# A change to a kernel

A Trainium2 kernel in raw Bass. Each change is traced through the code before it is run; then its result is given, and at the end why.

## The inputs

From the reference program:

~~~python
kernel_name = 'mk_conv_attn_hybrid_d2_conv_nhwc128_r4_824e5c'
~~~

The reference program's inputs, by name, type and shape:

~~~text
x: float32 [16, 16, 16, 32]
L0_conv_w_qkv: float32 [32, 384]
L0_conv_w_out: float32 [128, 32]
L0_conv_b_out: float32 [32]
L0_conv_g_ln: float32 [32]
L0_conv_b_ln: float32 [32]
L1_attn_Wq: float32 [32, 32]
L1_attn_Wk: float32 [32, 32]
L1_attn_Wv: float32 [32, 32]
L1_ffn_W: float32 [32, 32]
L1_ffn_V: float32 [32, 32]
L1_ffn_gamma: float32 [32]
L1_ffn_beta: float32 [32]
~~~

## The kernel

This version passes the check below. Parts that the changes do not touch are left out, as marked.

~~~python
from contextlib import ExitStack
import numpy as np
import concourse.bass as bass
from concourse import mybir
ALU = mybir.AluOpType
ACT = mybir.ActivationFunctionType
F32 = mybir.dt.float32
BF16 = mybir.dt.bfloat16
I32 = mybir.dt.int32
AX_X = mybir.AxisListType.X
P = 128
def conv_attn_rnn(nc, x, w_qkv, w_out, b_out, g_ln, b_ln, w_q, w_k, w_v, w_ffn, v_ffn, gamma, beta, out):
    B, HH, WW, C = x.shape
    T = HH * WW
    G = P // C
    R = B // G
    HALVES = T // P
    HEADS = w_out.shape[0] // C
    TW = HALVES * P
    RC = G * HALVES * C
    ATTN_SCALE = float(C) ** -0.5
    MASKED = -1e30
    EPS = 1e-5
    assert (P, G, R, HALVES, HEADS) == (128, 4, 4, 2, 4)
    STRIDE = 8
    CHUNKS = T // STRIDE
    WARM = 12
    LEAD = -(-WARM // STRIDE)
    STEPS = WARM + STRIDE
    AGREE = 2.0 ** -20
    EARLY = (4, 1, 1)
    with ExitStack() as ctx:
        def sb(name, shape, dt=F32):
            return ctx.enter_context(nc.sbuf_tensor(name, shape, dt))
        def sem(name):
            return ctx.enter_context(nc.semaphore(name))
        bank = [ctx.enter_context(nc.psum_tensor(f"bank{i}", [P, 512], F32)) for i in range(8)]
# ... lines 38 to 76 left out
        gn_rs = sb("gn_rs", [P, R])
        xnT = sb("xnT", [P, R, TW])
        xnT_b = sb("xnT_b", [P, R, TW], BF16)
        xn1 = sb("xn1", [P, R, HALVES, G, C + 1])
        xb = sb("xb", [P, R, G * HALVES, C])
# ... lines 82 to 100 left out
        tn = sb("tn", [P, 2, R, HALVES, G, C])
        tnT = sb("tnT", [P, R, TW])
        tnT_b = sb("tnT_b", [P, R, TW], BF16)
        uT = sb("uT", [P, R, TW])
        uT_b = sb("uT_b", [P, R, TW], BF16)
        v1 = sb("v1", [P, R, HALVES, G, 2 * C])
        smax_b = sb("smax_b", [P, R, HALVES, G], BF16)
        sshift = sb("sshift", [P, R, P], BF16)
        probsT = eqk[:, :, :, 0:3 * P]
        pvT = z4[:].rearrange("p r k c -> p r (k c)")[:, :, 0:2 * TW].rearrange("p r (b t) -> p r b t", b=2)
        psum_r = sb("psum_r", [P, R, G * HALVES])
        attn = sb("attn", [P, R, G * HALVES, C])
        t2 = sb("t2", [P, R, G * HALVES, C])
        tn2T = sb("tn2T", [P, R, TW])
        wxT = sb("wxT", [P, R, TW])
        bn_stats = sb("bn_stats", [P, R, 6])
        bn_mv = sb("bn_mv", [P, 2])
# ... lines 118 to 164 left out
        s_out = sem("s_out")
        s_z4 = sem("s_z4")
        s_z = sem("s_z")
        s_t1 = sem("s_t1")
# ... lines 169 to 174 left out
        s_tnT = sem("s_tnT")
        s_tnTb = sem("s_tnTb")
        s_u = sem("s_u")
        s_uT = sem("s_uT")
        s_uTb = sem("s_uTb")
        s_v1 = sem("s_v1")
        s_maxB = sem("s_maxB")
        s_redB = sem("s_redB")
        s_negB = sem("s_negB")
        s_shB = sem("s_shB")
        s_st = sem("s_st")
        s_expB = sem("s_expB")
        s_pv = sem("s_pv")
        s_pvT = sem("s_pvT")
        s_pvk = sem("s_pvk")
        s_attn = sem("s_attn")
# ... lines 191 to 195 left out
        s_bnp = sem("s_bnp")
        s_bnve = sem("s_bnve")
        s_bnrs = sem("s_bnrs")
        s_wxn = sem("s_wxn")
        s_zero = sem("s_zero")
        s_pre = sem("s_pre")
        s_y = sem("s_y")
        s_yT = sem("s_yT")
        s_fin = sem("s_fin")
        s_stored = sem("s_stored")
        s_worst = sem("s_worst")
        s_votes = sem("s_votes")
        s_flag = sem("s_flag")
        s_mm = sem("s_mm")
        s_state = sem("s_state")
        s_kept = sem("s_kept")
        def batches(dram, r, h):
            rows = dram.rearrange("(g r) (h q) w c -> r h (q w) g c", g=G, h=HALVES)
            return rows[r, h]
        def place(s):
            at = (s - WARM) // STRIDE
            return (s - WARM) % STRIDE, at, max(0, -at)
        def step_by_step(engine):
            engine.wait_ge(s_flag, 1)
            return engine.If(engine.value_load(again[0:1, 0:1], min_val=0, max_val=P) > 0)
        xbank = [bank[4], bank[5], bank[6], bank[5]]
        assert R == 4
        def neg_banks(r):
            return (bank[7], bank[7]) if r == 0 else (bank[5], bank[5])
        block = ctx.enter_context(nc.Block())
        @block.sync
        def _(sp):
            def load(r):
                for h in range(HALVES):
                    sp.dma_start(x_tok[:, r, h], batches(x, r, h)).then_inc(s_x[r], 16)
            load(0)
            sp.dma_start(w_raw[:, 0:3 * P], w_qkv).then_inc(s_wraw, 16)
            load(1)
            load(2)
            sp.dma_start(wout_sb[:], w_out).then_inc(s_wout, 16)
            sp.dma_start(brow[C:C + 1, :], b_out.rearrange("(a c) -> a c", a=1)).then_inc(s_wout, 16)
            load(3)
            sp.dma_start(gln_bc[:], g_ln.partition_broadcast(P)).then_inc(s_lnp, 16)
            sp.dma_start(bln_bc[:], b_ln.partition_broadcast(P)).then_inc(s_lnp, 16)
            for n, w in enumerate((w_q, w_k, w_v, w_ffn, v_ffn)):
                sp.dma_start(w_raw[:, 3 * P + n * C:3 * P + (n + 1) * C], w).then_inc(s_wsmall, 16)
            for n, w in enumerate((gamma, beta)):
                at = 3 * P + 5 * C + n
                sp.dma_start(w_raw[:, at:at + 1], w.rearrange("(c a) -> c a", a=1)).then_inc(s_wsmall, 16)
            def store(time):
                for r in range(R):
                    sp.wait_ge(s_fin, time * R + r + 1)
                    for h in range(HALVES):
                        sp.dma_start(batches(out, r, h), out_tok[:, r, h]).then_inc(s_stored, 16)
            store(0)
# ... lines 251 to 255 left out
        def _(pool):
            count = [0]
            def link(ins):
                count[0] += 1
                ins.then_inc(s_pool, 1)
                pool.wait_ge(s_pool, count[0])
            def select(t, op, fill, base, pattern, mult=1):
                return pool.affine_select(out=t, in_=t, compare_op=op, fill=fill, base=base,
                                          pattern=pattern, channel_multiplier=mult)
# ... lines 265 to 270 left out
            def gn(r):
                pool.wait_ge(s_gnve, r + 1)
                pool.tensor_tensor(gn_rs[:, r:r + 1], gn_ve[:, r:r + 1], halfneg[:, 0:1], ALU.pow).then_inc(s_gnrs, 1)
            def gn_cast(r):
                pool.wait_ge(s_xnT, r + 1)
                pool.tensor_copy(xnT_b[:, r], xnT[:, r]).then_inc(s_xnTb, 1)
# ... lines 277 to 300 left out
            link(pool.memset(groupavg[:], 0.0))
            for g in range(G - 1):
                link(select(groupavg[:], ALU.not_equal, 1.0 / G, -C * g, [[0, G], [-1, C]]))
            select(groupavg[:], ALU.not_equal, 1.0 / G, -C * (G - 1), [[0, G], [-1, C]]).then_inc(s_const, 1)
            def heads(r):
                pool.wait_ge(s_z4, G * (r + 1))
                link(pool.tensor_tensor(z4[:, r, :, 0:2 * C], z4[:, r, :, 0:2 * C], z4[:, r, :, 2 * C:4 * C], ALU.add))
                pool.tensor_tensor(z[:, r], z4[:, r, :, 0:C], z4[:, r, :, C:2 * C], ALU.add).then_inc(s_z, 1)
                pool.wait_ge(s_z, r + 1)
                link(pool.tensor_tensor(zg[:, r], z[:, r], gln_bc[:, None, :].broadcast_to([P, 8, C]), ALU.mult))
            def power(n, r):
                pool.wait_ge(s_ve[n], r + 1)
                pool.tensor_tensor(ln_rs[:, n, r], ln_ve[:, n, r], halfneg[:], ALU.pow).then_inc(s_rs[n], 1)
                if n == 0:
                    pool.wait_ge(s_rs[0], r + 1)
                    link(pool.tensor_tensor(zg[:, r], zg[:, r],
                                            ln_rs[:, 0, r][:, :, None].broadcast_to([P, G * HALVES, C]), ALU.mult))
                    pool.tensor_tensor(t1[:, r], zg[:, r], xb[:, r], ALU.add).then_inc(s_t1, 1)
            heads(0)
            pool.wait_ge(s_xb, R)
            power(0, 0)
            heads(1)
            power(1, 0)
            power(0, 1)
            heads(2)
            power(1, 1)
            power(0, 2)
            power(1, 2)
            heads(3)
            power(0, 3)
            power(1, 3)
            for r in range(R):
                power(2, r)
            pool.wait_ge(s_bnve, 1)
            pool.tensor_tensor(bn_sc[:, 1:2], bn_sc[:, 0:1], halfneg[:, 0:1], ALU.pow).then_inc(s_bnrs, 1)
            pool.memset(state[:, :, 0:STRIDE - 1], 0.0).then_inc(s_kept, 1)
            with step_by_step(pool):
                with pool.Fori(0, CHUNKS) as j:
                    pool.wait_ge(s_state, (j + 1) * STRIDE + 1)
                    pool.tensor_copy(ys[:, :, bass.ds(j, 1), :], state[:, :, None, :]).then_inc(s_kept, 1)
        @block.scalar
        def _(act):
            def evac(dst, src, ready, n, done):
                act.wait_ge(ready, n)
                act.copy(dst, src).then_inc(done, 1)
            evac(wqkv4[:], bank[0][:, 0:3 * P], s_rep, 1, s_wqkv4)
            def xn1_out(r):
                evac(xn1[:, r, :, :, 0:C], xbank[r][:, 0:256].rearrange("p (h g c) -> p h g c", h=2, g=G),
                     s_xnk, r + 1, s_xn1)
            def exp_a(r):
                for g in range(G):
                    act.wait_ge(s_qk, r * G + g + 1)
                    act.activation(eqk[:, r, g], bank[g][:], ACT.Exp).then_inc(s_expA, 1)
            def square(n, src, r):
                act.wait_ge(s_sqin[n], r + 1)
                act.activation(sq[:, n, r], src[:, r], ACT.Square).then_inc(s_sq[n], 1)
            def square_z(r):
                act.wait_ge(s_z, r + 1)
                act.activation(sq[:, 0, r], z[:, r], ACT.Square).then_inc(s_sq[0], 1)
            def gram_out(r):
                evac(gram[:, r], bank[4][0:C + 1, :], s_gram, r + 1, s_gramS)
            def project(r):
                evac(tnT[:, r], bank[5][:, 0:TW], s_T, r + 1, s_tnT)
                evac(tnT_b[:, r], bank[5][:, 0:TW], s_T, r + 1, s_tnTb)
                evac(uT[:, r], bank[6][:, 0:TW], s_u, r + 1, s_uT)
                evac(uT_b[:, r], bank[6][:, 0:TW], s_u, r + 1, s_uTb)
                evac(v1[:, r, :, :, 0:C], bank[6][:, 256:512].rearrange("p (h g c) -> p h g c", h=2, g=G),
                     s_u, r + 1, s_v1)
            def values_out(r):
                evac(pvT[:, r], bank[7][:].rearrange("p (b t) -> p b t", b=2), s_pv, 2 * (r + 1), s_pvT)
            def exp_b(r):
                for g in range(G):
                    act.wait_ge(s_st, r * G + g + 1)
                    act.activation(probsT[:, r, g], bank[g][:, 0:3 * P], ACT.Exp).then_inc(s_expB, 1)
            def finish(r):
                evac(tn2T[:, r], bank[4][:, 0:TW], s_T2, r + 1, s_tn2T)
                evac(wxT[:, r], bank[4][:, 0:TW], s_wx, r + 1, s_wxS)
            def square_1(r):
                square(1, tc[:, 0], r)
            def square_2(r):
                square(2, tc[:, 1], r)
            for r in range(3):
                xn1_out(r)
            exp_a(0)
            xn1_out(3)
            gram_out(0)
            evac(small4[:], bank[7][:, 0:5 * C + 2], s_rep, 2, s_small4)
            for r in range(1, R):
                exp_a(r)
                if r >= 2:
                    square_z(r - 2)
                if r == R - 1:
                    project(0)
                    square_1(1)
                gram_out(r)
                if r == 2:
                    square_1(0)
            square_z(2)
            exp_b(0)
            project(1)
            square_1(2)
            project(2)
            square_z(3)
            exp_b(1)
            square_1(3)
            values_out(0)
            project(3)
            square_2(0)
            exp_b(2)
            values_out(1)
            finish(0)
            square_2(1)
            exp_b(3)
            values_out(2)
            finish(1)
            square_2(2)
            values_out(3)
            finish(2)
            square_2(3)
            act.activation(table_in[:], halfneg[:, 0:1], ACT.Sigmoid)
            finish(3)
            for s in range(STEPS):
                m, at, j0 = place(s)
                dst = warm[:, s, :, j0:] if s < WARM else ys[:, :, :, s - WARM]
                if s == 0:
                    act.wait_ge(s_rows, 2)
                    act.wait_ge(s_wxn, 1)
                    src = wxn[:, m, :, 0:CHUNKS - j0]
                else:
                    act.wait_ge(s_pre, s)
                    src = bank[s % 2][:, 0:R * CHUNKS].rearrange("p (r j) -> p r j", r=R)[:, :, j0:]
                act.activation(dst, src, ACT.Sigmoid).then_inc(s_y, 1)
            with step_by_step(act):
                with act.Fori(0, CHUNKS) as j:
                    act.wait_ge(s_kept, j + 1)
                    for m in range(STRIDE):
                        act.wait_ge(s_mm, j * STRIDE + (m + 1))
                        act.activation(state[:, :, m], bank[m % 4][:, 0:R], ACT.Sigmoid).then_inc(s_state, 1)
        @block.vector
        def _(dve):
            count = [0]
            def link(ins):
                count[0] += 1
                ins.then_inc(s_dve, 1)
                dve.wait_ge(s_dve, count[0])
            dve.memset(qshift[:], 0.0)
            dve.memset(kshift[:], 0.0)
            dve.memset(sshift[:], 0.0)
# ... lines 449 to 455 left out
            def gn_stats_of(r):
                dve.wait_ge(s_xT, r + 1)
                link(dve.bn_stats(gn_stats[:, r], xbank[r][:, 0:TW]))
                link(dve.bn_aggr(gn_mv[:, r], gn_stats[:, r]))
                dve.tensor_scalar(gn_ve[:, r:r + 1], gn_mv[:, r, 1:2], EPS, None, ALU.add).then_inc(s_gnve, 1)
            def gn_apply(r):
                dve.wait_ge(s_gnrs, r + 1)
                dve.tensor_scalar(xnT[:, r], xbank[r][:, 0:TW], gn_mv[:, r, 0:1], gn_rs[:, r:r + 1],
                                  ALU.subtract, ALU.mult).then_inc(s_xnT, 1)
            def weights_1():
# ... lines 466 to 479 left out
            def weights_2():
                dve.wait_ge(s_wpe, 1)
                dve.tensor_copy(wv_t[:], bank[7][:, 0:C]).then_inc(s_wev, 1)
            def weights_3():
                dve.wait_ge(s_wpe, 2)
                dve.tensor_copy(proj[0:C, 0:P], bank[7][0:C, 0:P]).then_inc(s_wev, 1)
            def weights_4():
                dve.wait_ge(s_small4, 1)
                dve.tensor_tensor(small_bd[:], small4[:, 0:5 * C].rearrange("p (n c) -> p n c", n=5)[:, :, None, :]
                                  .broadcast_to([P, 5, G, C]), blockmask[:, None].broadcast_to([P, 5, G, C]),
                                  ALU.mult).then_inc(s_wprep, 1)
            def weights_5():
                dve.wait_ge(s_wpe, 3)
                dve.tensor_scalar(score_bd[:], bank[7][:, 0:P], ATTN_SCALE, None, ALU.mult)
                dve.tensor_copy(wvT_bd[:], bank[7][:, P:2 * P])
                dve.tensor_copy(wT_bd[:], bank[7][:, 2 * P:3 * P])
                dve.tensor_copy(vT_bd[:], bank[7][:, 3 * P:4 * P]).then_inc(s_wev, 1)
                dve.memset(v1[:, :, :, :, C + 1:], 0.0)
                dve.memset(v1[:, :, :, :, C:C + 1], 1.0)
                dve.memset(warm[:, :, :, 0:LEAD], 0.0).then_inc(s_rows, 1)
            def max_a(r):
                for g in range(G):
                    dve.wait_ge(s_maxA, r * G + g + 1)
                    dve.tensor_reduce(qmax_b[:, r, :, g, :],
                                      bank[g][:, 0:256].rearrange("p (h e d) -> p h e d", h=2, d=C), AX_X, ALU.max)
                    dve.tensor_reduce(kmax_b[:, r, g:g + 1], bank[g][:, 256:512], AX_X, ALU.max).then_inc(s_redA, 1)
            def shift_a(r):
                dve.wait_ge(s_negA, r + 1)
                dve.tensor_copy(qshift[0:32, r], neg_banks(r)[0][0:32, 384:])
                dve.tensor_copy(kshift[0:G, r], neg_banks(r)[1][0:G, 256:384]).then_inc(s_shA, 1)
            def contexts(r):
                m = [bank[5 + half][:, 0:272].rearrange("p (g n) -> p g n", g=2) for half in range(2)]
                for half in range(2):
                    dve.wait_ge(s_ctx, 2 * r + half + 1)
                    ins = dve.reciprocal(ksum_r[:, r, 2 * half:2 * half + 2], m[half][:, :, P])
                link(ins)
                for g in range(G):
                    ins = dve.scalar_tensor_tensor(
                        out=ctxo[:, r, g, 0:P], in0=m[g // 2][:, g % 2, 0:P], scalar=ksum_r[:, r, g:g + 1],
                        in1=blockmask[:].rearrange("p h c -> p (h c)"), op0=ALU.mult, op1=ALU.mult)
                    if g % 2:
                        ins.then_inc(s_ctxS, 1)
            def heads(r, gs):
                for g in gs:
                    dve.wait_ge(s_out, r * G + g + 1)
                    o = bank[(7, 4)[g % 2]][:, 0:264].rearrange("p (h n) -> p h n", h=2)
                    rq = qsum_r[:, r, g].rearrange("p (h e) -> p h e", h=2)
                    link(dve.reciprocal(rq, o[:, :, P:P + HEADS]))
                    dve.tensor_tensor(z4[:, r].rearrange("p (h g) (e c) -> p g h e c", h=2, e=HEADS)[:, g],
                                      o[:, :, 0:P].rearrange("p h (e c) -> p h e c", e=HEADS),
                                      rq[:, :, :, None].broadcast_to([P, 2, HEADS, C]), ALU.mult).then_inc(s_z4, 1)
            def bc(t):
                return t[:, :, None].broadcast_to([P, G * HALVES, C])
            def variance(n, r):
                dve.wait_ge(s_sq[n], r + 1)
                link(dve.tensor_reduce(ln_sum[:, n, r], sq[:, n, r], AX_X, ALU.add))
                dve.tensor_scalar(ln_ve[:, n, r], ln_sum[:, n, r], 1.0 / C, EPS, ALU.mult, ALU.add).then_inc(s_ve[n], 1)
            def center(n, src, r):
                link(dve.tensor_reduce(ln_mean[:, n, r], src[:, r], AX_X, ALU.add))
                link(dve.tensor_scalar(ln_mean[:, n, r], ln_mean[:, n, r], 1.0 / C, None, ALU.mult))
                dve.tensor_tensor(tc[:, n - 1, r], src[:, r], bc(ln_mean[:, n, r]), ALU.subtract).then_inc(s_sqin[n], 1)
            def normalize(n, r):
                dve.wait_ge(s_rs[n], r + 1)
                dve.tensor_tensor(tn[:, n - 1, r].rearrange("p h g c -> p (h g) c"), tc[:, n - 1, r],
                                  bc(ln_rs[:, n, r]), ALU.mult).then_inc(s_tn[n - 1], 1)
            def gain(r):
                dve.wait_ge(s_t1, r + 1)
                center(1, t1, r)
            def max_b(r):
                for g in range(G):
                    dve.wait_ge(s_maxB, r * G + g + 1)
                    dve.tensor_reduce(smax_b[:, r, 0, g:g + 1], bank[g][:, 0:P], AX_X, ALU.max)
                    dve.tensor_reduce(smax_b[:, r, 1, g:g + 1], bank[g][:, P:3 * P], AX_X, ALU.max).then_inc(s_redB, 1)
            def shift_b(r):
                dve.wait_ge(s_negB, r + 1)
                dve.tensor_copy(sshift[0:8, r], bank[5][0:8, 0:P]).then_inc(s_shB, 1)
            def attend(r):
                dve.wait_ge(s_pvk, r + 1)
                pv = bank[7][:].rearrange("p (k n) -> p k n", n=2 * C)
                link(dve.reciprocal(psum_r[:, r], pv[:, :, C]))
                dve.tensor_tensor(attn[:, r], pv[:, :, 0:C], bc(psum_r[:, r]), ALU.mult).then_inc(s_attn, 1)
                dve.wait_ge(s_attn, r + 1)
                link(dve.tensor_tensor(t2[:, r], attn[:, r], t1[:, r], ALU.add))
                center(2, t2, r)
            def wx_stats(r):
                dve.wait_ge(s_wxS, r + 1)
                link(dve.bn_stats(bn_stats[:, r], wxT[:, r]))
            gn_stats_of(0)
            dve.wait_ge(s_wqkv4, 1)
            dve.tensor_copy(wqk4_b[:], wqkv4[:, 0:2 * P]).then_inc(s_wqkb, 1)
            gn_apply(0)
            dve.wait_ge(s_xnT, 1)
            dve.tensor_copy(xnT_b[:, 0], xnT[:, 0]).then_inc(s_xnTb, 1)
            gn_stats_of(1)
            gn_apply(1)
            gn_stats_of(2)
            max_a(0)
            weights_2()
            gn_apply(2)
            shift_a(0)
            gn_stats_of(3)
            weights_1()
            gn_apply(3)
            weights_3()
            for r in range(R):
                if r >= 3:
                    normalize(1, r - 3)
                if r >= 1:
                    heads(r - 1, (0, 1))
                if r >= 2:
                    variance(0, r - 2)
                if r + 1 < R:
                    max_a(r + 1)
                    shift_a(r + 1)
                if r == 0:
                    weights_4()
                    weights_5()
                if r >= 1:
                    heads(r - 1, (2, 3))
                if r == 3:
                    gain(1)
                contexts(r)
                if r == 2:
                    gain(0)
                    variance(1, 0)
            max_b(0)
            variance(1, 1)
            shift_b(0)
            variance(0, 2)
            heads(3, (0, 1))
            normalize(1, 1)
            gain(2)
            variance(1, 2)
            max_b(1)
            normalize(1, 2)
            heads(3, (2, 3))
            shift_b(1)
            variance(0, 3)
            gain(3)
            for r in range(R):
                if r + 2 < R:
                    max_b(r + 2)
                    if r == 0:
                        variance(1, 3)
                        normalize(1, 3)
                    shift_b(r + 2)
                attend(r)
                variance(2, r)
                normalize(2, r)
                if r >= 1:
                    wx_stats(r - 1)
            wx_stats(R - 1)
            link(dve.bn_aggr(bn_mv[:], bn_stats[:].rearrange("p r n -> p (r n)")))
            link(dve.tensor_copy(bn_in[:, 0:1], bn_mv[:, 0:1]))
            dve.scalar_tensor_tensor(out=bn_in[:, 1:2], in0=bn_mv[:, 0:1], scalar=bn_mv[:, 0:1], in1=bn_mv[:, 1:2],
                                     op0=ALU.mult, op1=ALU.add).then_inc(s_bnin, 1)
            dve.wait_ge(s_bnp, 1)
            link(dve.tensor_copy(bn_tot[:], bank[6][:, 0:2]))
            link(dve.tensor_tensor(bn_sc[:, 2:3], bn_tot[:, 0:1], bn_tot[:, 0:1], ALU.mult))
            link(dve.tensor_tensor(bn_sc[:, 3:4], bn_tot[:, 1:2], bn_sc[:, 2:3], ALU.subtract))
            dve.tensor_scalar(bn_sc[:, 0:1], bn_sc[:, 3:4], EPS, None, ALU.add).then_inc(s_bnve, 1)
            dve.wait_ge(s_bnrs, 1)
            link(dve.tensor_tensor(bn_sc[:, 4:5], bn_sc[:, 1:2], gam4, ALU.mult))
            link(dve.tensor_tensor(bn_sc[:, 5:6], bn_tot[:, 0:1], bn_sc[:, 4:5], ALU.mult))
            link(dve.tensor_tensor(bn_sc[:, 6:7], bet4, bn_sc[:, 5:6], ALU.subtract))
            for s in range(STRIDE):
                m = place(s)[0]
                dve.tensor_scalar(wxn[:, m], wxT[:].rearrange("p r (j m) -> p m r j", m=STRIDE)[:, m],
                                  bn_sc[:, 4:5], bn_sc[:, 6:7], ALU.mult, ALU.add).then_inc(s_wxn, 1)
            def residual(time):
                for r in range(R):
                    dve.wait_ge(s_yT, time * R + r + 1)
                    dve.tensor_tensor(
                        out_tok[:, r].rearrange("p h g c -> p (h g c)"), bank[4 + r][:, 0:TW],
                        t2[:, r].rearrange("p k c -> p (k c)"), ALU.add).then_inc(s_fin, 1)
            dve.memset(state[:, :, STRIDE - 1:], 0.0).then_inc(s_state, 1)
            residual(0)
            link(dve.tensor_tensor(diff[:], warm[:, WARM - 1, :, 1:], ys[:, :, 0:CHUNKS - 1, STRIDE - 1], ALU.subtract))
            link(dve.tensor_tensor(diff[:], diff[:], diff[:], ALU.mult))
            link(dve.tensor_reduce(worst[:, 0:1], diff[:].rearrange("p r j -> p (r j)"), AX_X, ALU.max))
            dve.tensor_scalar(worst[:, 1:2], worst[:, 0:1], AGREE ** 2, None, ALU.is_gt).then_inc(s_worst, 1)
            dve.wait_ge(s_votes, 1)
# ... lines 662 to 666 left out
        def _(pe):
            def rows(t, g):
                return t[C * g:C * (g + 1)]
            def keep_awake(n, blocks=4):
                for _ in range(n):
                    pe.matmul(bank[7][:, 0:blocks * P], ident_b[:], ident_b[:, None, :].broadcast_to([P, blocks, P]),
                              start=True, stop=True)
            rep = rep_id[:].rearrange("p g c -> p (g c)")
            def x_in(r):
                pe.wait_ge(s_x[r], 16 * HALVES)
                if r == 3:
                    pe.wait_ge(s_xn1, 2)
                for h in range(HALVES):
                    ins = pe.transpose(xbank[r][:, h * P:(h + 1) * P], x_tok[:, r, h].rearrange("p g c -> p (g c)"),
                                       ident[:])
                ins.then_inc(s_xT, 1)
            def x_back(r):
                pe.wait_ge(s_xnT, r + 1)
                for h in range(HALVES):
                    ins = pe.transpose(xbank[r][:, h * P:(h + 1) * P], xnT[:, r, h * P:(h + 1) * P], ident[:])
                ins.then_inc(s_xnk, 1)
            def value_weights():
                pe.transpose(bank[7][:, 0:C], wqkv4[0:C, 2 * P:3 * P], ident[0:C, 0:C]).then_inc(s_wpe, 1)
            def projection():
                pe.wait_ge(s_wev, 1)
                pe.wait_ge(s_wprep, 1)
                pe.matmul(bank[7][0:C, 0:P], wv_t[:], wout_bd[:].rearrange("p h c -> p (h c)"),
                          start=True, stop=True).then_inc(s_wpe, 1)
            def small_rows():
                pe.wait_ge(s_wsmall, 16 * 7)
                pe.wait_ge(s_wev, 2)
                pe.matmul(bank[7][:, 0:5 * C + 2], rep, w_raw[:, 3 * P:], start=True, stop=True).then_inc(s_rep, 1)
            def small_blocks():
                pe.wait_ge(s_wprep, 2)
                bd = [small_bd[:, n].rearrange("p g c -> p (g c)") for n in range(5)]
                pe.matmul(bank[7][:, 0:P], bd[0], bd[1], start=True, stop=True)
                for n in range(3):
                    ins = pe.transpose(bank[7][:, (n + 1) * P:(n + 2) * P], bd[2 + n], ident[:])
                ins.then_inc(s_wpe, 1)
# ... lines 706 to 718 left out
            def neg_a(r):
                if r == 0:
                    pe.wait_ge(s_wev, 1)
                if r == 1:
                    pe.wait_ge(s_xn1, R)
                pe.wait_ge(s_redA, G * (r + 1))
                pe.matmul(neg_banks(r)[0][0:32, 384:], qmax_b[:, r].rearrange("p h g e -> p (h g e)"), negid_b[:],
                          start=True, stop=True)
                pe.matmul(neg_banks(r)[1][0:G, 256:384], kmax_b[:, r], negid_b[:], start=True, stop=True).then_inc(s_negA, 1)
            def queries(r):
                for g in range(G):
                    pe.wait_ge(s_redA, r * G + g + 1)
                    pe.matmul(bank[g][:, 0:256], rows(wqkv4, g)[:, 0:P], rows(xnT, g)[:, r, :],
                              start=True, stop=True)
            def keys(r, h):
                for g in range(G):
                    pe.matmul(bank[g][:, 256 + h * P:256 + (h + 1) * P], rows(xnT, g)[:, r, h * P:(h + 1) * P],
                              rows(wqkv4, g)[:, P:2 * P], start=False, stop=True, skip_group_check=True)
            def shifts_a(r):
                pe.wait_ge(s_shA, r + 1)
                if r == 0:
                    pe.wait_ge(s_const, 1)
                for g in range(G):
                    for h in range(HALVES):
                        pe.matmul(bank[g][:, h * P:(h + 1) * P], sel32[:, h * G + g, :], qshift[:, r],
                                  start=False, stop=True, skip_group_check=True)
                    for h in range(HALVES):
                        ins = pe.matmul(bank[g][:, 256 + h * P:256 + (h + 1) * P], sel4[:, g, :], kshift[:, r],
                                        start=False, stop=True, skip_group_check=True)
                    ins.then_inc(s_qk, 1)
            def grams(r):
                if r == 0:
                    pe.wait_ge(s_xn1, 1)
                if r:
                    pe.wait_ge(s_z4, G * (r - 1) + 2 if r + 1 < R else G * r)
                for g in range(G):
                    pe.wait_ge(s_expA, r * G + g + 1)
                    for h in range(HALVES):
                        ins = pe.matmul(bank[4][0:C + 1, g * P:(g + 1) * P], xn1[:, r, h, g, :],
                                        eqk[:, r, g, 256 + h * P:256 + (h + 1) * P], start=(h == 0), stop=(h == 1))
                ins.then_inc(s_gram, 1)
            def contexts(r):
                pe.wait_ge(s_gramS, r + 1)
                if r == 0:
                    pe.wait_ge(s_wev, 2)
                if r + 1 < R:
                    pe.wait_ge(s_shA, r + 2)
                for g in range(G):
                    ins = pe.matmul(bank[5 + g // 2][:, 136 * (g % 2):136 * (g % 2) + P + 1],
                                    gram[:, r, g * P:(g + 1) * P], proj[:], start=True, stop=True)
                    if g % 2:
                        ins.then_inc(s_ctx, 1)
            def outs(r, gs):
                if r == 0 and gs[0] == 0:
                    pe.wait_ge(s_wev, 3)
                for g in gs:
                    pe.wait_ge(s_ctxS, 2 * r + g // 2 + 1)
                    if r * G + g >= 2:
                        pe.wait_ge(s_z4, r * G + g - 1)
                    if g == 3 and r + 2 < R:
                        pe.wait_ge(s_gramS, r + 2)
                    for h in range(HALVES):
                        ins = pe.matmul(bank[(7, 4)[g % 2]][:, h * 132:(h + 1) * 132], eqk[:, r, g, h * P:(h + 1) * P],
                                        ctxo[:, r, g, :], start=True, stop=True)
                    ins.then_inc(s_out, 1)
            def turn(r):
                if r >= 1:
                    pe.wait_ge(s_tnTb, r)
                    pe.wait_ge(s_shB, max(1, r - 1))
                pe.wait_ge(s_tn[0], r + 1)
                for h in range(HALVES):
                    ins = pe.transpose(bank[5][:, h * P:(h + 1) * P], tn[:, 0, r, h].rearrange("p g c -> p (g c)"),
                                       ident[:])
                ins.then_inc(s_T, 1)
            def project(r):
                if r:
                    pe.wait_ge(s_v1, r)
                pe.wait_ge(s_tnT, r + 1)
                pe.matmul(bank[6][:, 0:TW], score_bd[:], tnT[:, r], start=True, stop=True)
                for h in range(HALVES):
                    ins = pe.matmul(bank[6][:, 256 + h * P:256 + (h + 1) * P], tnT[:, r, h * P:(h + 1) * P],
                                    wvT_bd[:], start=True, stop=True)
                ins.then_inc(s_u, 1)
            def max_b(r):
                if r == 0:
                    pe.wait_ge(s_const, 3)
                pe.wait_ge(s_tnTb, r + 1)
                pe.wait_ge(s_uTb, r + 1)
                if r:
                    pe.wait_ge(s_expB, r * G)
                else:
                    pe.wait_ge(s_expA, R * G)
                for h in range(HALVES):
                    for g in range(G):
                        pe.matmul(bank[g][:, h * P:h * P + (h + 1) * P], rows(uT_b, g)[:, r, h * P:(h + 1) * P],
                                  rows(tnT_b, g)[:, r, 0:(h + 1) * P], start=(h == 0), stop=True,
                                  skip_group_check=(h == 1))
                for g in range(G):
                    for h in range(HALVES):
                        ins = pe.matmul(bank[g][:, 2 * h * P:(2 * h + 1) * P], ident_b[:], mask_ts[:],
                                        start=False, stop=True, skip_group_check=True)
                    ins.then_inc(s_maxB, 1)
            def neg_b(r):
                pe.wait_ge(s_redB, G * (r + 1))
                if r == 0:
                    pe.wait_ge(s_ctxS, 2 * R)
                else:
                    pe.wait_ge(s_tnTb, min(r + 2, R))
                pe.matmul(bank[5][0:8, 0:P], smax_b[:, r].rearrange("p h g -> p (h g)"), negid_b[:],
                          start=True, stop=True).then_inc(s_negB, 1)
            def scores(r, ks):
                for g in range(G):
                    pe.wait_ge(s_redB, r * G + g + 1)
                    pe.matmul(bank[g][:, 256 * ks:256 * ks + TW - ks * P], rows(tnT, g)[:, r, ks * P:(ks + 1) * P],
                              rows(uT, g)[:, r, ks * P:TW], start=(ks == 0), stop=True,
                              skip_group_check=(ks == 1))
            def masks(r):
                for g in range(G):
                    for ks in range(HALVES):
                        pe.matmul(bank[g][:, 256 * ks:256 * ks + P], ident_b[:], mask_st[:],
                                  start=False, stop=True, skip_group_check=True)
            def shifts_b(r):
                pe.wait_ge(s_shB, r + 1)
                for g in range(G):
                    for ks in range(HALVES):
                        for qs in range(ks, HALVES):
                            at = 256 * ks + (qs - ks) * P
                            ins = pe.matmul(bank[g][:, at:at + P], sel8[:, qs * G + g, :], sshift[:, r],
                                            start=False, stop=True, skip_group_check=True)
                    ins.then_inc(s_st, 1)
            def values(r, b):
                if r:
                    pe.wait_ge(s_attn, r)
                else:
                    pe.wait_ge(s_z4, G * R)
                pe.wait_ge(s_v1, r + 1)
                for g in (2 * b, 2 * b + 1):
                    pe.wait_ge(s_expB, r * G + g + 1)
                    for ks in range(HALVES):
                        ins = pe.matmul(bank[7][64 * (g % 2):64 * (g % 2) + 64, b * TW + ks * P:(b + 1) * TW],
                                        v1[:, r, ks, g, :], probsT[:, r, g, 256 * ks:TW + ks * P],
                                        start=(ks == 0), stop=(ks == 1))
                ins.then_inc(s_pv, 1)
            def values_back(r):
                pe.wait_ge(s_pvT, r + 1)
                for h in range(HALVES):
                    for b in range(2):
                        ins = pe.transpose(bank[7][:, (2 * h + b) * P:(2 * h + b + 1) * P],
                                           pvT[:, r, b, h * P:(h + 1) * P], ident[:])
                ins.then_inc(s_pvk, 1)
            def turn_2(r):
                pe.wait_ge(s_tn[1], r + 1)
                if r:
                    pe.wait_ge(s_wxS, r)
                for h in range(HALVES):
                    ins = pe.transpose(bank[4][:, h * P:(h + 1) * P], tn[:, 1, r, h].rearrange("p g c -> p (g c)"),
                                       ident[:])
                ins.then_inc(s_T2, 1)
            def ffn(r):
                pe.wait_ge(s_tn2T, r + 1)
                pe.matmul(bank[4][:, 0:TW], wT_bd[:], tn2T[:, r], start=True, stop=True).then_inc(s_wx, 1)
            pe.wait_ge(s_identb, 1)
            keep_awake(EARLY[0])
            pe.wait_ge(s_ident, 2)
            x_in(0)
            pe.wait_ge(s_wraw, 16)
            pe.matmul(bank[0][:, 0:3 * P], rep, w_raw[:, 0:3 * P], start=True, stop=True).then_inc(s_rep, 1)
            x_in(1)
            x_in(2)
            keep_awake(EARLY[1])
            x_back(0)
            pe.wait_ge(s_wqkv4, 1)
            max_a(0)
            x_back(1)
            keep_awake(EARLY[2])
# ... lines 894 to 902 left out
            for r in range(R):
                if r >= 1:
                    outs(r - 1, (0, 1))
                if r + 1 < R:
                    max_a(r + 1)
# ... lines 908 to 910 left out
                    if r == 0:
                        small_rows()
                    queries(r + 1)
                    neg_a(r + 1)
                    if r == 0:
                        small_blocks()
                    outs(r - 1, (2,) if r else ())
                    keys(r + 1, 0)
                    outs(r - 1, (3,) if r else ())
                    contexts(r)
                    keys(r + 1, 1)
                    shifts_a(r + 1)
                else:
                    turn(0)
                    outs(r - 1, (2, 3))
                    project(0)
                    grams(r)
                    pe.wait_ge(s_tnTb, 1)
                    pe.wait_ge(s_v1, 1)
                    contexts(r)
            max_b(0)
            outs(3, (0, 1))
            scores(0, 0)
            neg_b(0)
            scores(0, 1)
            masks(0)
            shifts_b(0)
            turn(1)
            project(1)
            for r in range(R):
                if r >= 1:
                    values(r - 1, 0)
                if r + 1 < R:
                    max_b(r + 1)
                if r == 0:
                    outs(3, (2, 3))
                if r >= 1:
                    values(r - 1, 1)
                if r + 2 < R:
                    turn(r + 2)
                if r >= 2:
                    turn_2(r - 2)
                if r + 1 < R:
                    scores(r + 1, 0)
                if r + 1 < R:
                    neg_b(r + 1)
                if r >= 1:
                    values_back(r - 1)
                if r + 2 < R:
                    project(r + 2)
                if r >= 2:
                    ffn(r - 2)
                if r + 1 < R:
                    scores(r + 1, 1)
                    masks(r + 1)
                    shifts_b(r + 1)
            values(3, 0)
            values(3, 1)
            values_back(3)
            for r in range(2, R):
                turn_2(r)
                ffn(r)
            keep_awake(4)
            pe.wait_ge(s_bnin, 1)
            pe.matmul(bank[6][:, 0:2], groupavg[:].rearrange("p g c -> p (g c)"), bn_in[:],
                      start=True, stop=True).then_inc(s_bnp, 1)
            keep_awake(6)
            def part(s):
                return bank[s % 2][:, 0:R * CHUNKS].rearrange("p (r j) -> p r j", r=R)
            def inputs(s):
                m, at, j0 = place(s)
                if s >= 3:
                    pe.wait_ge(s_y, s - 1)
                if s < STRIDE:
                    pe.wait_ge(s_wxn, s + 1)
                pe.matmul(part(s)[:, :, j0:], ident[:], wxn[:, m, :, j0 + at:CHUNKS + at], start=True, stop=False)
            inputs(1)
            for s in range(1, STEPS):
                j0 = place(s)[2]
                src = warm[:, s - 1, :, j0:] if s <= WARM else ys[:, :, :, s - 1 - WARM]
                pe.wait_ge(s_y, s)
                pe.matmul(part(s)[:, :, j0:], vT_bd[:], src, start=False, stop=True).then_inc(s_pre, 1)
# ... lines 993 to 995 left out
            def back(time):
                for r in range(R):
                    if time:
                        pe.wait_ge(s_fin, R)
                    else:
                        pe.wait_ge(s_y, STEPS)
                    for h in range(HALVES):
                        js = slice(h * CHUNKS // 2, (h + 1) * CHUNKS // 2)
                        ins = pe.transpose(bank[4 + r][:, h * P:(h + 1) * P],
                                           ys[:, r, js].rearrange("p j m -> p (j m)"), ident[:])
                    ins.then_inc(s_yT, 1)
# ... lines 1007 to 1018 left out
_INS = ["x", "L0_conv_w_qkv", "L0_conv_w_out", "L0_conv_b_out", "L0_conv_g_ln", "L0_conv_b_ln", "L1_attn_Wq",
        "L1_attn_Wk", "L1_attn_Wv", "L1_ffn_W", "L1_ffn_V", "L1_ffn_gamma", "L1_ffn_beta"]
def kernel(**inputs):
# ... lines 1022 to 1025 left out
    for name in _INS:
        a = np.ascontiguousarray(inputs[name])
        arrays[f"in_{name}_dram"] = a
        args.append(nc.dram_tensor(f"in_{name}_dram", a.shape, mybir.dt.from_np(a.dtype), kind="ExternalInput").ap())
    shape = np.asarray(inputs["x"]).shape
    args.append(nc.dram_tensor("out_0_dram", shape, F32, kind="ExternalOutput").ap())
# ... lines 1032 to 1035 left out
~~~

## The check

Each version is built for the chip and then run in the instruction-level simulator with its race detector on. The run must end, and the outputs must be finite and agree with the reference within bounds. A version can fail by a data race, a semaphore race, a deadlock, NaN or inf, wrong values, a read of memory that it has not written, or a refusal by the build. The simulator fills memory that was never written with NaN and refuses most reads of bytes that still belong to an earlier tile.

## Change 1, to the kernel above

~~~diff
--- before.py
+++ after.py
@@ -220,6 +220,7 @@
             return engine.If(engine.value_load(again[0:1, 0:1], min_val=0, max_val=P) > 0)
         xbank = [bank[4], bank[5], bank[6], bank[5]]
         assert R == 4
+        vbank = [bank[7], bank[7], bank[7], bank[5]]
         def neg_banks(r):
             return (bank[7], bank[7]) if r == 0 else (bank[5], bank[5])
         block = ctx.enter_context(nc.Block())
@@ -325,8 +326,8 @@
             heads(2)
             power(1, 1)
             power(0, 2)
+            heads(3)
             power(1, 2)
-            heads(3)
             power(0, 3)
             power(1, 3)
             for r in range(R):
@@ -359,21 +360,23 @@
                 act.activation(sq[:, 0, r], z[:, r], ACT.Square).then_inc(s_sq[0], 1)
             def gram_out(r):
                 evac(gram[:, r], bank[4][0:C + 1, :], s_gram, r + 1, s_gramS)
-            def project(r):
+            def turned(r):
                 evac(tnT[:, r], bank[5][:, 0:TW], s_T, r + 1, s_tnT)
                 evac(tnT_b[:, r], bank[5][:, 0:TW], s_T, r + 1, s_tnTb)
+            def projected(r):
+                evac(uT_b[:, r], bank[6][:, 0:TW], s_u, r + 1, s_uTb)
                 evac(uT[:, r], bank[6][:, 0:TW], s_u, r + 1, s_uT)
-                evac(uT_b[:, r], bank[6][:, 0:TW], s_u, r + 1, s_uTb)
                 evac(v1[:, r, :, :, 0:C], bank[6][:, 256:512].rearrange("p (h g c) -> p h g c", h=2, g=G),
                      s_u, r + 1, s_v1)
             def values_out(r):
-                evac(pvT[:, r], bank[7][:].rearrange("p (b t) -> p b t", b=2), s_pv, 2 * (r + 1), s_pvT)
+                evac(pvT[:, r], vbank[r][:].rearrange("p (b t) -> p b t", b=2), s_pv, 2 * (r + 1), s_pvT)
             def exp_b(r):
                 for g in range(G):
                     act.wait_ge(s_st, r * G + g + 1)
                     act.activation(probsT[:, r, g], bank[g][:, 0:3 * P], ACT.Exp).then_inc(s_expB, 1)
-            def finish(r):
+            def turned_2(r):
                 evac(tn2T[:, r], bank[4][:, 0:TW], s_T2, r + 1, s_tn2T)
+            def ffn_out(r):
                 evac(wxT[:, r], bank[4][:, 0:TW], s_wx, r + 1, s_wxS)
             def square_1(r):
                 square(1, tc[:, 0], r)
@@ -390,35 +393,43 @@
                 if r >= 2:
                     square_z(r - 2)
                 if r == R - 1:
-                    project(0)
+                    turned(0)
+                    projected(0)
                     square_1(1)
                 gram_out(r)
                 if r == 2:
                     square_1(0)
             square_z(2)
             exp_b(0)
-            project(1)
+            turned(1)
+            projected(1)
             square_1(2)
-            project(2)
             square_z(3)
+            turned(2)
             exp_b(1)
+            projected(2)
+            values_out(0)
             square_1(3)
-            values_out(0)
-            project(3)
+            turned(3)
             square_2(0)
             exp_b(2)
+            projected(3)
             values_out(1)
-            finish(0)
+            turned_2(0)
+            ffn_out(0)
             square_2(1)
             exp_b(3)
             values_out(2)
-            finish(1)
+            turned_2(1)
+            ffn_out(1)
+            values_out(3)
             square_2(2)
-            values_out(3)
-            finish(2)
             square_2(3)
+            turned_2(2)
+            ffn_out(2)
             act.activation(table_in[:], halfneg[:, 0:1], ACT.Sigmoid)
-            finish(3)
+            turned_2(3)
+            ffn_out(3)
             for s in range(STEPS):
                 m, at, j0 = place(s)
                 dst = warm[:, s, :, j0:] if s < WARM else ys[:, :, :, s - WARM]
@@ -555,7 +566,7 @@
                 dve.tensor_copy(sshift[0:8, r], bank[5][0:8, 0:P]).then_inc(s_shB, 1)
             def attend(r):
                 dve.wait_ge(s_pvk, r + 1)
-                pv = bank[7][:].rearrange("p (k n) -> p k n", n=2 * C)
+                pv = vbank[r][:].rearrange("p (k n) -> p k n", n=2 * C)
                 link(dve.reciprocal(psum_r[:, r], pv[:, :, C]))
                 dve.tensor_tensor(attn[:, r], pv[:, :, 0:C], bc(psum_r[:, r]), ALU.mult).then_inc(s_attn, 1)
                 dve.wait_ge(s_attn, r + 1)
@@ -608,27 +619,36 @@
             variance(0, 2)
             heads(3, (0, 1))
             normalize(1, 1)
+            heads(3, (2, 3))
             gain(2)
+            max_b(1)
             variance(1, 2)
-            max_b(1)
+            shift_b(1)
             normalize(1, 2)
-            heads(3, (2, 3))
-            shift_b(1)
             variance(0, 3)
             gain(3)
-            for r in range(R):
-                if r + 2 < R:
-                    max_b(r + 2)
-                    if r == 0:
-                        variance(1, 3)
-                        normalize(1, 3)
-                    shift_b(r + 2)
-                attend(r)
-                variance(2, r)
-                normalize(2, r)
-                if r >= 1:
-                    wx_stats(r - 1)
-            wx_stats(R - 1)
+            max_b(2)
+            variance(1, 3)
+            attend(0)
+            shift_b(2)
+            normalize(1, 3)
+            variance(2, 0)
+            normalize(2, 0)
+            max_b(3)
+            attend(1)
+            shift_b(3)
+            wx_stats(0)
+            variance(2, 1)
+            normalize(2, 1)
+            attend(2)
+            wx_stats(1)
+            variance(2, 2)
+            attend(3)
+            normalize(2, 2)
+            variance(2, 3)
+            normalize(2, 3)
+            wx_stats(2)
+            wx_stats(3)
             link(dve.bn_aggr(bn_mv[:], bn_stats[:].rearrange("p r n -> p (r n)")))
             link(dve.tensor_copy(bn_in[:, 0:1], bn_mv[:, 0:1]))
             dve.scalar_tensor_tensor(out=bn_in[:, 1:2], in0=bn_mv[:, 0:1], scalar=bn_mv[:, 0:1], in1=bn_mv[:, 1:2],
@@ -784,7 +804,7 @@
             def turn(r):
                 if r >= 1:
                     pe.wait_ge(s_tnTb, r)
-                    pe.wait_ge(s_shB, max(1, r - 1))
+                    pe.wait_ge(s_shB, r)
                 pe.wait_ge(s_tn[0], r + 1)
                 for h in range(HALVES):
                     ins = pe.transpose(bank[5][:, h * P:(h + 1) * P], tn[:, 0, r, h].rearrange("p g c -> p (g c)"),
@@ -823,10 +843,12 @@
                 if r == 0:
                     pe.wait_ge(s_ctxS, 2 * R)
                 else:
-                    pe.wait_ge(s_tnTb, min(r + 2, R))
+                    pe.wait_ge(s_tnTb, r + 1)
                 pe.matmul(bank[5][0:8, 0:P], smax_b[:, r].rearrange("p h g -> p (h g)"), negid_b[:],
                           start=True, stop=True).then_inc(s_negB, 1)
             def scores(r, ks):
+                if ks == 0:
+                    pe.wait_ge(s_uT, r + 1)
                 for g in range(G):
                     pe.wait_ge(s_redB, r * G + g + 1)
                     pe.matmul(bank[g][:, 256 * ks:256 * ks + TW - ks * P], rows(tnT, g)[:, r, ks * P:(ks + 1) * P],
@@ -847,15 +869,17 @@
                                             start=False, stop=True, skip_group_check=True)
                     ins.then_inc(s_st, 1)
             def values(r, b):
-                if r:
+                if r == 0:
+                    pe.wait_ge(s_z4, G * R)
+                elif r < 3:
                     pe.wait_ge(s_attn, r)
                 else:
-                    pe.wait_ge(s_z4, G * R)
+                    pe.wait_ge(s_shB, R)
                 pe.wait_ge(s_v1, r + 1)
                 for g in (2 * b, 2 * b + 1):
                     pe.wait_ge(s_expB, r * G + g + 1)
                     for ks in range(HALVES):
-                        ins = pe.matmul(bank[7][64 * (g % 2):64 * (g % 2) + 64, b * TW + ks * P:(b + 1) * TW],
+                        ins = pe.matmul(vbank[r][64 * (g % 2):64 * (g % 2) + 64, b * TW + ks * P:(b + 1) * TW],
                                         v1[:, r, ks, g, :], probsT[:, r, g, 256 * ks:TW + ks * P],
                                         start=(ks == 0), stop=(ks == 1))
                 ins.then_inc(s_pv, 1)
@@ -863,7 +887,7 @@
                 pe.wait_ge(s_pvT, r + 1)
                 for h in range(HALVES):
                     for b in range(2):
-                        ins = pe.transpose(bank[7][:, (2 * h + b) * P:(2 * h + b + 1) * P],
+                        ins = pe.transpose(vbank[r][:, (2 * h + b) * P:(2 * h + b + 1) * P],
                                            pvT[:, r, b, h * P:(h + 1) * P], ident[:])
                 ins.then_inc(s_pvk, 1)
             def turn_2(r):
@@ -935,33 +959,30 @@
             scores(0, 1)
             masks(0)
             shifts_b(0)
-            turn(1)
-            project(1)
             for r in range(R):
-                if r >= 1:
+                if r == 0:
+                    turn(1)
+                    outs(3, (2, 3))
+                else:
                     values(r - 1, 0)
                 if r + 1 < R:
-                    max_b(r + 1)
-                if r == 0:
-                    outs(3, (2, 3))
+                    project(r + 1)
                 if r >= 1:
                     values(r - 1, 1)
-                if r + 2 < R:
-                    turn(r + 2)
+                if r + 1 < R:
+                    max_b(r + 1)
                 if r >= 2:
                     turn_2(r - 2)
-                if r + 1 < R:
-                    scores(r + 1, 0)
-                if r + 1 < R:
-                    neg_b(r + 1)
                 if r >= 1:
                     values_back(r - 1)
-                if r + 2 < R:
-                    project(r + 2)
                 if r >= 2:
                     ffn(r - 2)
                 if r + 1 < R:
+                    scores(r + 1, 0)
+                    neg_b(r + 1)
                     scores(r + 1, 1)
+                    if r + 2 < R:
+                        turn(r + 2)
                     masks(r + 1)
                     shifts_b(r + 1)
             values(3, 0)
~~~

### Trace

**Step 1. The hunks, in order.**
- `vbank = [bank[7], bank[7], bank[7], bank[5]]`: a table for the value banks.
- Pool: `heads(3)` now precedes `power(1, 2)`. Touches z4, z, zg, `s_z`, `s_rs[1]`.
- ACT: `project` becomes `turned` and `projected`. uT_b is now copied before uT. `finish` becomes `turned_2` and `ffn_out`. `values_out` reads `vbank[r]`.
- ACT schedule: calls reordered from `project(1)` to `finish(3)`.
- DVE: `attend` reads `vbank[r]`; the tail after `normalize(1, 1)` is reordered and unrolled.
- PE: `turn` waits `s_shB >= r`; `neg_b` waits `s_tnTb >= r+1`; `scores(r, 0)` waits `s_uT >= r+1`.
- PE: `values(3, b)` waits `s_shB >= 4` instead of `s_attn >= 3`. `values` and `values_back` use `vbank[r]`.
- PE schedule: the r loop is reordered; `turn(r + 2)` sits between `scores(r+1, 1)` and `masks(r+1)`.

**Step 2. Pool order.** Can `heads(3)`, waiting `s_z4 >= 16`, block something that z4 needs? DVE runs `heads(3,(0,1))`, `normalize(1,1)`, `heads(3,(2,3))`. `normalize(1,1)` needs `s_rs[1] >= 2`, from `power(1,1)`, still ahead of `heads(3)`. The PE side needs `turn(1)` (`s_tn[0] >= 2`) before `outs(3,(2,3))`, and `normalize(1,1)` supplies that. z4 reaches 16 without `power(1,2)`. `gain(2)` needs `power(0,2)`, also ahead. No cycle here.

**Step 3. First trip, PE r=0.** `turn(1)` waits `s_tnTb>=1`, `s_shB>=1`; `shift_b(0)` follows `neg_b(0)`, already issued. `project(1)` waits `s_v1>=1`, `s_tnT>=2`, given by `turned(1)` after `exp_b(0)`. `exp_b(0)` needs `s_st` 4 from `shifts_b(0)`, issued before the loop. `max_b(1)` needs `s_tnTb` 2, `s_uTb` 2, `s_expB` 4, all from ACT before `square_1(2)`. `scores(1,0)` needs `s_uT` 2 and DVE `max_b(1)`, after `gain(2)`, whose `s_t1>=3` was met in step 2. DVE `variance(1,2)` needs `square_1(2)`, directly after `projected(1)`. `shift_b(1)` follows `neg_b(1)`.

**Step 4. Is `turn(2)` before `shifts_b(1)` circular?** It wants `s_shB>=2` and `s_tn[0]>=3`. `normalize(1,2)` needs `power(1,2)`: z4=16 and `s_ve[1]>=3` from `variance(1,2)`. None of these needs `exp_b(1)`. ACT reaches `square_1(2)`, `square_z(3)`, `turned(2)` in that order; `turned(2)` needs only `turn(2)`. Then `exp_b(1)` takes the following `shifts_b(1)`. The order closes.

**Step 5. Middle trip, r=1.** `values(0,0)` needs z4 16 and `s_expB` 2. `project(2)` needs `s_v1>=2`, `s_tnT>=3`. `max_b(2)` needs `s_uTb>=3` and `s_expB>=8`: ACT has `exp_b(1)` then `projected(2)`. `values_out(0)` takes `s_pv>=2`; `values_back(0)` follows. DVE runs `variance(0,3)`, `gain(3)`, `max_b(2)`, `variance(1,3)`, `attend(0)`, `shift_b(2)`, `normalize(1,3)`. `square_1(3)` sits after `values_out(0)`, and the PE has issued both value halves. `attend(0)` gets `s_pvk` 1 before `scores(2,0)`. `neg_b(2)` feeds `shift_b(2)`, and `turn(3)` gets `s_shB` 3 and `s_tn[0]` 4. `square_2(0)` is behind `turned(3)`, but `variance(2,0)` is behind `normalize(1,3)`, so `turn(3)` can proceed first.

**Step 6. r=2, r=3 and the tail.** `values(1,0)` has `s_attn>=1`; `project(3)` has `s_v1>=3`; `max_b(3)` has `s_expB>=12` from `exp_b(2)`. `turn_2(0)` needs `normalize(2,0)`, before DVE `max_b(3)`. `values_back(1)` needs `values_out(1)`, then `turned_2(0)` and `ffn_out(0)` serve `ffn(0)`. `neg_b(3)` gives `s_negB` 4, so `shift_b(3)` passes after `attend(1)`. `wx_stats(0)` uses `ffn_out(0)`. At r=3, `values(2,*)` has `s_attn>=2`; `turn_2(1)` has `normalize(2,1)` and `s_wxS` 1. `values_back(2)` follows `exp_b(3)` and `values_out(2)`. `wx_stats(1)` needs `ffn(1)`, which depends on neither `attend(3)` nor `square_2(2)`. ACT `values_out(3)` precedes `square_2(2)`: `s_pv` 8 needs `s_shB` 4 and `s_expB` 16, both available. `variance(2,2)`, `attend(3)`, `normalize(2,2)`, `variance(2,3)` then drain, and ACT does `turned_2(2)` after `square_2(3)`. No wait is left without its source.

**Step 7. Bank 5.** Does a PE write meet an open read?
- `turn(r)` overwrites `shift_b(r-1)`'s source and `turned(r-1)`'s source; `s_shB>=r` and `s_tnTb>=r` cover both. The old `max(1, r-1)` would not, as `turn(2)` now follows `neg_b(1)`.
- `neg_b(r)` overwrites `turned(r)`'s source; `s_tnTb>=r+1` covers it, and `turn(r+1)` is issued later. `neg_b(0)` keeps `s_ctxS>=8` for the contexts reads.
- `values(3,0)` comes after `neg_b(3)`, whose reader is `shift_b(3)`: `s_shB>=R`. `turned(3)` was covered by `s_tnTb>=4`.
- `values_out(3)`, `values_back(3)` and `attend(3)` chain through `s_pv` 8, `s_pvT` 4, `s_pvk` 4, all using `vbank[3]`.
- Later use by `back(0)` is behind `s_bnin`, set after `attend(3)`.

The Trainium skill's PSUM page asks for guarding by bank × quadrant; each pair here waits on the whole prior access.

**Step 8. Banks 7, 4, 6.** Bank 7: `values(0)` waits z4 16, so heads are done; `values(1)` and `values(2)` wait `s_attn` 1 and 2. `values(3)` no longer touches it, so losing `s_attn>=3` there is harmless. `keep_awake(4)` overwrites bank 7 after `ffn(3)`, which follows `normalize(2,3)` and so `attend(2)`. Bank 4: `turn_2(0)` follows the z4 16 wait; later ones wait `s_wxS`. Bank 6: `project(r)` waits `s_v1>=r`, the last ACT read in `projected`. The skill's TensorE page calls ACT strict FIFO, and the v1 copy remains last after the uT swap. `project(1)` also follows `neg_b(0)`'s `s_ctxS>=8`, so DVE has read bank 6.

**Step 9. Banks 0 to 3 and accumulation.** `turn` between `scores(r+1,1)` and `masks(r+1)` uses bank 5 only, so the bits in banks 0 to 3 stand. Splitting `values(r,0)` and `values(r,1)` around `project` is safe: each g group starts and stops before b=1 clears bits, and data stays. `max_b(r)` still waits `s_expB >= r*G`; `scores` waits `s_redB` per g.

**Step 10. SBUF operands.** uT is now copied after uT_b, so does `scores` read uT too early? `pe.wait_ge(s_uT, r + 1)` sits in `ks == 0`, and `ks == 1` follows it. `max_b` keeps `s_uTb`. pvT overlays z4: Pool's last z4-dependent work for r is signalled by `s_z`, which ACT awaited in `square_z(r)` before `values_out(r)`; `square_z(3)` is ahead of `values_out(0)`. probsT overlays eqk: `outs(3,(2,3))` is issued ahead of every `shifts_b(3)`, and `exp_b(3)` waits `s_st`. DVE neighbours in the new tail use slots indexed by r, and `normalize` reads tc only after the sqin, square, variance, power chain. `bn_aggr` follows linked `wx_stats`.

**Step 11. Semaphores.** Every touched semaphore keeps one incrementing engine with r in ascending order; thresholds remain cumulative. The r order within each of `s_pv`, `s_T`, `s_u`, `s_tn` is 0,1,2,3. Lines 82 to 100, holding some allocations, are left out; nothing printed suggests an alias beyond z4 and eqk.

**Step 12. Weighing.** No fault was found. The riskiest new access is `values(3, b)` writing bank 5, closed by `pe.wait_ge(s_shB, R)` together with `neg_b(3)`'s `s_tnTb` wait. The forecast is that the version passes, with residual doubt on the left-out allocations.

Verdict before the run: it passes the check (chance of passing: 90 in 100).

### Result

The version passed the check.

## Why change 1 passed

A near version failed with a data race:

~~~text
RaceCondition: Single-core race (core 0)
READ(uT) without proper synchronization with prior op WRITE(uT) which is Activation instruction #44, but this READ is only synchronized with Activation instructions through #43.
Prior Instruction I-395 : ACT TensorCopy wait:S[s_u]>=2 out=[dt.float32@uT_set+256:[[1024, 128], [1, 256]]] in=[dt.float32@bank6_set:[[512, 128], [1, 256]]]  update:S[s_uT]++1
Current Instruction I-1595 :  PE Matmult wait:S[s_redB]>=5 out=[dt.float32@bank0_set:[[512, 128], [1, 256]]] in=[dt.float32@uT_set+256:[[1024, 32], [1, 256]], dt.float32@tnT_set+256:[[1024, 32], [1, 128]]] start_tensor_calc=True stop_tensor_calc=True tile_size=(32, 128) tile_position=(0, 0) 
~~~

From that version to this one:

~~~diff
--- before.py
+++ after.py
@@ -848,4 +848,6 @@
                           start=True, stop=True).then_inc(s_negB, 1)
             def scores(r, ks):
+                if ks == 0:
+                    pe.wait_ge(s_uT, r + 1)
                 for g in range(G):
                     pe.wait_ge(s_redB, r * G + g + 1)
~~~

The likeliest place to break was the swap in `projected`: the `uT_b` copy now comes before the `uT` copy. In the kernel before change 1 `uT` was copied first. The `s_uTb` wait in PE `max_b(r)` therefore also covered the `uT` that `scores` reads. After the swap it proves only the earlier copy.

The near version lacks `pe.wait_ge(s_uT, r + 1)`. Its message names the ACT write of `uT` (`s_u>=2`, so r = 1) and the matmul waiting `s_redB>=5`, which is `scores(1, 0)` with g = 0. PE knows ACT only through #43, likely the `uT_b` copy, and the `uT` copy is #44. The deciding rule is the message's: a read needs proper synchronization that reaches its writer.

By the printed code, other waits cover the remaining trips. `pe.wait_ge(s_v1, 1)` stands before `scores(0, 0)`. `values_back(0)` and `values_back(1)` wait for `values_out(0)` and `values_out(1)`, which ACT issues after `projected(2)` and `projected(3)`, and they precede `scores(2, 0)` and `scores(3, 0)`. For r = 1 no such wait comes before `scores(1, 0)`: the waits in `turn(2)` and `s_v1>=2` in `project(2)` both come after it. The added line closes that gap. The stale read on a chip was not run.

The trace in hindsight. The forecast was right. Step 10 decided it: it asked whether `scores` reads `uT` too early after the swap and closed that with `pe.wait_ge(s_uT, r + 1)`. It did not work out that only r = 1 depends on that line. Step 12 instead ranked `values(3, b)` on bank 5 as the riskiest access; no run tests that guard by removing it. One clause of step 7 overstates: the old `max(1, r-1)` wait alone would not cover `shift_b(r-1)`, but `turn(r)` also waits `s_tn[0]>=r+1`, and DVE issues `shift_b(r-1)` before the `normalize(1, r)` that raises it. The other steps hold. Step 11 rested partly on left-out allocations, and the pass settles that doubt for the simulator, as it does the wait order traced in steps 2 to 6.

To carry over. When two copies on one engine swap order, list every consumer that relied on the later copy's semaphore to cover the earlier one, and check trip by trip that each still waits on its own writer.
